# A change to a kernel

A Trainium2 kernel in raw Bass. Each change is traced through the code before it is run; then its result is given, and at the end why.

## The inputs

From the reference program:

~~~python
kernel_name = 'mk_adj_preln_d2_adj_64_d6db37'
_drawn_inputs = setup_inputs
def setup_inputs(seed: int = 0):
    np.random.seed(seed)
    _w = jnp.asarray
    def _rec_inputs():
        import jax
        import jax.numpy as jnp
        _gk = jax.random.key(seed)
        x = -0.0005207 + 1.001 * jax.random.normal(jax.random.fold_in(_gk, 1), (16, 1024, 64), jnp.float32)
        _w = (1.0 + jnp.arange(1024, dtype=jnp.float32)) ** -0.5
        _w = _w / _w.mean()
        _pij = jnp.clip(0.00390625 * _w[:, None] * _w[None, :], 0.0, 1.0)
        _a = jax.random.uniform(jax.random.fold_in(_gk, 2), (16, 1024, 1024)) < _pij
        _a = jnp.logical_or(_a, jnp.eye(1024, dtype=bool))
        _af = _a.astype(jnp.float32)
        _af = _af * jax.random.uniform(jax.random.fold_in(_gk, 3), (16, 1024, 1024), jnp.float32, 0.05, 1)
        adj = _af
        _nm = jnp.ones((16, 1024), dtype=bool)
        nodemask = _nm
        return x, adj, nodemask
    x, adj, nodemask = _rec_inputs()
    def _L0_gnn_setup():
        import jax, jax.numpy as jnp
        import numpy as np
        key = jax.random.key(seed)
        k1, k2 = jax.random.split(key)
        B, N, D = (8, 4096, 64)
        x = jax.random.normal(k1, (B, N, D), dtype=jnp.float32)
        A = jax.random.uniform(k2, (B, N, N), dtype=jnp.float32)
        return {'x': x, 'A': A}
    _L0_gnn_all = _L0_gnn_setup()
    _L0_gnn_in = {k: v for k, v in _L0_gnn_all.items() if k in ()}
    del _L0_gnn_all
    def _L1_gnn_setup():
        import jax, jax.numpy as jnp
        import numpy as np
        B, N, C, H = (8, 512, 64, 128)
        T, K = (10, 2)
        TAUS = (0.25, 0.5, 0.75)
        WTS = (0.25, 0.5, 0.25)
        EPS_GIN = 0.0
        AVG_DEG = 32.0
        key = jax.random.key(seed)
        ks = jax.random.split(key, 6)
        x = jax.random.normal(ks[0], (B, N, C), jnp.float32)
        u = jax.random.uniform(ks[1], (B, N, N))
        a = u < AVG_DEG / N
        adj = jnp.maximum(a, jnp.swapaxes(a, 1, 2)).astype(jnp.float32)
        mask = jax.random.bernoulli(ks[2], 0.9, (B, N))
        W1 = jax.random.normal(ks[3], (C, H), jnp.float32) / np.float32(np.sqrt(C))
        b1 = jnp.zeros((H,), jnp.float32)
        W2 = jax.random.normal(ks[4], (H, C), jnp.float32) / np.float32(np.sqrt(H))
        b2 = jnp.zeros((C,), jnp.float32)
        return {'x': x, 'adj': adj, 'mask': mask, 'W1': W1, 'b1': b1, 'W2': W2, 'b2': b2}
    _L1_gnn_all = _L1_gnn_setup()
    _L1_gnn_in = {k: v for k, v in _L1_gnn_all.items() if k in ('W1', 'b1', 'W2', 'b2', )}
    del _L1_gnn_all
    return {
        "x": x,
        "adj": adj,
        "nodemask": nodemask,
        "L1_gnn_W1": _L1_gnn_in["W1"],
        "L1_gnn_b1": _L1_gnn_in["b1"],
        "L1_gnn_W2": _L1_gnn_in["W2"],
        "L1_gnn_b2": _L1_gnn_in["b2"],
    }
def setup_inputs(seed=0):
    import zlib
    import numpy as np
    out = dict(_drawn_inputs(seed))
    spreads = {'L1_gnn_b1': (0.0, 0.1), 'L1_gnn_b2': (0.0, 0.1)}
    factors = {}
    for name, (base, spread) in spreads.items():
        noise = np.random.default_rng([zlib.crc32(name.encode()), seed]).standard_normal(out[name].shape)
        drawn = base * np.exp(spread * noise) if base else spread * noise
        out[name] = jnp.asarray(drawn.astype(out[name].dtype))
    for name, factor in factors.items():
        out[name] = (out[name] * factor).astype(out[name].dtype)
    return out
~~~

## The kernel

This version passes the check below. Parts that the changes do not touch are left out, as marked.

~~~python
import itertools
from collections import Counter
from contextlib import ExitStack
import concourse.bass as bass
from concourse import mybir
ALU = mybir.AluOpType
ACT = mybir.ActivationFunctionType
F32 = mybir.dt.float32
F16 = mybir.dt.float16
I32 = mybir.dt.int32
AX = mybir.AxisListType.X
B, N, C, H = 16, 1024, 64, 128
P = 128
T = N // P
NP = B // 2
TAUS = (0.25, 0.5, 0.75)
WTS = (0.25, 0.5, 0.25)
HSCALE = 4096.0
BIG = 1.0e9
NOMATCH = 9999.0
COLS = 512
CLAG, HEAD = 1, 10
ROW = N + 2 * C + 2 * C + 8
R_H1, R_X1, R_NV, R_NB, R_DST, R_MK = N, N + 2 * C, N + 4 * C, N + 4 * C + 2, N + 4 * C + 4, N + 4 * C + 6
FEAT = ROW - R_X1
BLOCKS = {"b2a": (1, 512, 256), "b2b": (0, 768, 256), "hub": (1, 0, 128), "b1": (0, 128, 384)}
LANES1 = [384, 384, 384, 384, 360, 208, 112, 48]
LANES2 = [512, 512, 352, 160]
CHUNKS = (
    [[("b2a", 1, 1, 256), ("b2a", 2, 1, 256)], [("b2a", 3, 1, 160), ("b2b", 1, 1, 256), ("b2b", 2, 1, 96)]]
    + [[("hub", d, 1, 128) for d in range(d0, min(d0 + 4, 16))] for d0 in (1, 5, 9, 13)]
    + [[("hub", 16, 16, 32)], [("hub", 32, 32, 8), ("hub", 64, 64, 2)]]
    + [[("b1", d, 1, LANES1[d])] for d in range(1, 5)] + [[("b1", d, 1, LANES1[d]) for d in range(5, 8)]])
OF = {"b2": [0, 1], "hub": list(range(2, 8)), "b1": list(range(8, 13))}
HUB_LANES = 184
HUB_LISTS = [(0, 56, 128), (16, 12, 32), (32, 46, 8), (48, 2, 8), (64, 54, 2), (80, 10, 2), (96, 44, 2), (112, 0, 2)]
HUB_PARTS = [(32, 96, 16), (8, 24, 32), (2, 6, 64), (0, 2, 128)]
IOTAS = {16: 0, 32: 512, 64: 768}
NETS = {
    "b1": [[(0, 1), (2, 3)], [(4, 5), (6, 7)], [(0, 2), (1, 3)], [(4, 6), (5, 7)], [(1, 2), (5, 6)],
# ... lines 41 to 43 left out
LANES = {"b1": LANES1, "b2": LANES2}
RANK0 = {"b1": 128, "b2": 512, "hub": 0}
COEFS = {
# ... lines 47 to 50 left out
CF_ID, CF_BIASQ, CF_WQ, CF_EPS, CF_LOW, CF_KEY, CF_DST, CF_CAP, CF_N = 0, 128, 131, 134, 135, 136, 144, 152, 160
(CH_ID, CH_2K, CH_4K, CH_ONE, CH_512, CH_OFF, CH_SEL) = range(7)
def merge_stages(n):
    p = 1
    while p < n:
        k = p
        while k >= 1:
            yield p, k
            k //= 2
        p *= 2
def stage_views(x, p, k):
    if k == p:
        v = x.rearrange("q (b h p) n -> q b h (p n)", h=2, p=p)
        return v[:, :, 0, :], v[:, :, 1, :], None
    c = 2 * p // k
    v = x.rearrange("q (b c k) n -> q b c (k n)", c=c, k=k)
    return v[:, :, 1:c - 1:2, :], v[:, :, 2:c:2, :], v[:, :, 0:c:c - 1, :]
HUB_STAGES = [(16, p, k) for p, k in merge_stages(16)]
# ... lines 69 to 71 left out
    def __init__(self):
        self.steps, self.nth, self.count = [], {}, Counter()
        self.bank, self.uses = {}, Counter()
        self.m_left = []
    def do(self, kind, *args):
        self.nth[kind, *args] = self.count[kind]
        self.count[kind] += 1
        self.steps.append((kind, *args))
    def use(self, ring, *key):
        self.bank[ring, *key] = self.uses[ring]
        self.uses[ring] += 1
def plan():
    pl = Plan()
    do, use = pl.do, pl.use
    def pause(n):
        for _ in range(n):
            yield
    def first_layer(g, b):
        results, counts = [], []
        for t in range(T):
            do("adj", g, b, t)
            counts.append(t)
            if len(counts) > CLAG:
                do("cnt", g, b, counts.pop(0))
            if results:
                do("res", g, b, results.pop())
            for hf in range(2):
                yield
                do("msg", g, b, t, hf)
            if t % 4 == 3:
                results.append(t - 3)
            yield
        do("res", g, b, results.pop())
        while counts:
            do("cnt", g, b, counts.pop(0))
        yield
    def number(g, b):
        do("thin", g, b)
        for t in range(T):
            do("abs", g, b, t)
            if t == 1:
                do("n1", g, b)
            if t == 5:
                do("hi", g, b)
            if t >= 2:
                do("rem", g, b, t - 2)
                yield
        do("dg", g, b)
        do("rem", g, b, T - 2)
        do("rem", g, b, T - 1)
        for ch in range(2):
            use("T", "key", g, b, ch)
        do("key", g, b)
        yield
        do("lo", g, b)
        yield
        for k in range(T):
            for ch in range(2):
                use("T", "sc", g, b, k, ch)
                do("sc", g, b, k, ch)
            do("cn", g, b, k)
            if k >= 1:
                do("sca", g, b, k - 1)
            yield
        do("sca", g, b, T - 1)
        do("ldf", g, b)
        yield
    def prepare(g):
        do("n0", g)
        yield
        for b in range(2):
            yield from first_layer(g, b)
            yield from number(g, b)
        do("lx", g + 1) if g + 1 < NP else None
        yield
    def fill(g, blk):
        _, r0, width = BLOCKS[blk]
        for rt in range(r0 // P, (r0 + width) // P):
            for b in range(2):
                do("ldr", g, b, rt)
        for rt in range(r0 // P, (r0 + width) // P):
            for b in range(2):
                use("T", "pos", g, b, rt)
                do("pos", g, b, rt)
                use("T", "turn", g, b, rt)
                do("turn", g, b, rt)
                yield
    def coefficients(g):
        for b in range(2):
            do("dgv", g, b)
            for ch in range(2):
                use("T", "nvr", g, b, ch)
                do("nvr", g, b, ch)
            yield
        for ch in range(2):
            use("T", "flg", g, ch)
            do("flg", g, ch)
        for b in range(2):
            for ch in range(2):
                do("co", g, b, ch)
                yield
        do("any", g)
    def gather(g, blk):
        to_mul, to_copy = [], []
        for c in OF[blk]:
            use("G", g, c)
            for half in range(2):
                do("gd", g, c, half)
                if to_copy:
                    copy(to_copy.pop())
                if to_mul:
                    do("gm", *to_mul[0])
                    to_copy.append(to_mul.pop())
                to_mul.append((g, c, half))
                yield
        if to_copy:
            copy(to_copy.pop())
        do("gm", *to_mul[0])
        copy(to_mul[0])
    def copy(a):
        if a[-1]:
            do("gc", *a[:2])
    def compare(g, blk):
        for i in range(len(NETS[blk])):
            do("cmp", g, blk, i)
            if i == len(NETS[blk]) - 4:
                rows(g, blk, 0)
            yield
    def rows(g, blk, i):
        use("S", g, blk, i)
        do("cr", g, blk, i)
    def weigh(g, blk):
        n = len(COEFS[blk])
        if blk == "hub":
            rows(g, blk, 0)
        for i in range(n):
            if i + 1 < n:
                rows(g, blk, i + 1)
            do("wm", g, blk, i)
            yield
        if blk == "hub":
            do("red", g)
        else:
            pl.m_left.append(("wz", pl.count["wz"]))
            yield
        do("wz", g, blk)
        yield
    def sort_hub(g, i0, i1):
        if i0 == 0:
            do("slf", g)
        for i in range(i0, i1):
            do("bat", g, i)
            yield
    def finish(g):
        do("ov", g)
        yield
        for ch in range(2):
            for b in range(2):
                use("T", "f1", g, b, ch)
                do("f1", g, b, ch)
            use("T", "f2", g, ch)
            do("f2", g, ch)
            yield
        for ch in range(2):
            pl.m_left.append(("mk", pl.count["mk"]))
            do("yt", g, ch)
            yield
            do("mk", g, ch)
            yield
        for b in range(2):
            do("out", g, b)
    def mix(*gens):
        total = max(n for n, _ in gens)
        done = [0] * len(gens)
        for i in range(total):
            for j, (n, gen) in enumerate(gens):
                while done[j] * total < (i + 1) * n:
                    next(gen, None)
                    done[j] += 1
            yield
        for _, gen in gens:
            yield from gen
    def chain(*gens):
        for gen in gens:
            yield from gen
    def run(gen):
        for _ in gen:
            pass
    do("start")
    do("lx", 0)
    run(prepare(0))
    run(fill(0, "b2a"))
    run(fill(0, "b2b"))
    tail = iter(())
    for g in range(NP):
        early = chain(
            mix((4, gather(g, "b2")), (10, tail)),
            fill(g, "hub"),
            mix((12, gather(g, "hub")),
                (10, chain(coefficients(g), compare(g, "b2"), fill(g, "b1"), weigh(g, "b2")))),
            mix((10, gather(g, "b1")), (14, sort_hub(g, 0, HEAD))),
        )
        late = chain(sort_hub(g, HEAD, len(HUB_STAGES)), compare(g, "b1"), weigh(g, "b1"), weigh(g, "hub"))
        work = chain(early, late)
        if g + 1 < NP:
            run(mix((100, work), (90, chain(prepare(g + 1), fill(g + 1, "b2a"), fill(g + 1, "b2b")))))
        else:
            run(work)
        tail = finish(g)
    run(tail)
    return pl
class Once:
    def __init__(self, e):
        self.e, self.had = e, {}
    def wait_ge(self, sem, value):
        if self.had.get(id(sem), 0) < value:
            self.e.wait_ge(sem, value)
            self.had[id(sem)] = value
class Tally:
    def __init__(self):
        self.n = 0
    def up(self):
        self.n += 1
        return 1
def program(nc, x_d, adj_d, adjt_d, mask_d, w1_d, b1_d, w2_d, b2_d, cf_d, ch_d, ci_d, cr_d, row_d, h1_d, out_d):
    with ExitStack() as ctx:
        def sb(name, shape, dt=F32):
            return ctx.enter_context(nc.sbuf_tensor(name, shape, dt))
        def sem(name):
            return ctx.enter_context(nc.semaphore(name))
        psT = ctx.enter_context(nc.psum_tensor("psT", [P, 2, 512], F32))
        ps = {k: ctx.enter_context(nc.psum_tensor("ps" + k, [P, 512], F32)) for k in ("L", "S0", "S1", "G0", "G1", "M")}
        X = sb("X", [P, 2, T, C])
        H0A = sb("H0A", [P, 2 * T, C + 1])
        XC = sb("XC", [P, 2 * T, C])
        HL = sb("HL", [P, 2, 3, T, C], F16)
        ADJ = sb("ADJ", [P, 2, N])
        ADJT = sb("ADJT", [P, 2, 4, P])
        NEI = sb("NEI", [P, T, N + 2], F16)
        RM = sb("RM", [P, T, N], F16)
        VR = sb("VR", [P, T, ROW], F16)
        RR = sb("RR", [P, 2, R_X1], F16)
        FR = sb("FR", [P, 4, T, FEAT], F16)
        POS = [sb("POSA", [P, 2, T, 384], F16), sb("POSB", [P, 2, T, 256], F16)]
        OHB = sb("OHB", [P, 2, 2, 4 * COLS], F16)
        HUB = sb("HUB", [P, 2 * 16 * HUB_LANES])
        WA = {"b1": sb("W8", [P, 10, 384]), "b2": sb("W4", [P, 5, 512])}
        Z = sb("Z", [P, 2, N])
        COEF = sb("COEF", [P, 2, N], F16)
        RQ = sb("RQ", [P, 2, 512], F16)
        HID = sb("HID", [P, 2, 512])
        DG = sb("DG", [P, T, P], F16)
        ROWS = sb("ROWS", [P, N], F16)
        ANY = sb("ANY", [1, NP])
        CF = sb("CF", [P, CF_N])
        CH = sb("CH", [P, 7, P], F16)
        CI = sb("CI", [P, 896], F16)
# ... lines 329 to 332 left out
        MK = sb("MK", [P, B * T], F16)
        ST = sb("ST", [P, 6, 2 * T])
        SK = sb("SK", [P, 8, T])
        RS = sb("RS", [P, T])
        IDX = sb("IDX", [P, 2, T], I32)
        FLC = sb("FLC", [P, 2, T], F16)
        FB = sb("FB", [P, 5])
        MARK = sb("MARK", [P, 1])
        idf = CF[:, CF_ID:CF_ID + P]
        idh = CH[:, CH_ID, :]
        MU8 = HID[:, 1, 0:P // 4].bitcast(mybir.dt.uint8)
        RED = HUB[:, 2 * 16 * HUB_LANES - P:2 * 16 * HUB_LANES]
        fl_row, id_row = ROWS[0:1, :], ROWS[32:33, :]
        hb = [HUB[:, 16 * HUB_LANES * i:16 * HUB_LANES * (i + 1)] for i in range(2)]
        def feat(v, at, w=1):
            return v[:, :, at:at + 2 * w].bitcast(F32)
        d_const, d_x, d_sca, d_feat, d_h1 = (sem(n) for n in ("d_const", "d_x", "d_sca", "d_feat", "d_h1"))
        d_adj, d_adjt, d_row, d_out = (
            [sem(f"{n}{i}") for i in range(2)] for n in ("d_adj", "d_adjt", "d_row", "d_out"))
        CONST = 11 * 16
        t_full, p_msg, p_gm, p_cr, p_ws, p_yt, p_mask = (
            sem(n) for n in ("t_full", "p_msg", "p_gm", "p_cr", "p_ws", "p_yt", "p_mask"))
        t_empty, g_empty, a_sd, a_sign, a_nei, a_rank, a_abs, a_hi, a_cn, a_cq, a_slf, a_ov, a_in = (
            sem(n) for n in ("t_empty", "g_empty", "a_sd", "a_sign", "a_nei", "a_rank", "a_abs", "a_hi", "a_cn", "a_cq",
                             "a_slf", "a_ov", "a_in"))
# ... lines 358 to 365 left out
        nth, bank, steps = pl.nth, pl.bank, pl.steps
        def t_use(*key):
            return bank["T", *key]
        def t_bank(u):
            return psT[:, u % 2, :]
        def count_before(kind, step):
            return sum(1 for s in steps[:steps.index(step)] if s[0] == kind)
        GATHERED = {(g, blk): 1 + max(nth["gm", g, c, 1] for c in OF[blk]) for g in range(NP) for blk in OF}
        ROWED = {g: 1 + max(nth[s] for s in steps if s[0] == "cr" and s[1] == g) for g in range(NP)}
        SUMMED = {(s[1], s[2]): 1 + i for i, s in enumerate(s for s in steps if s[0] == "wz" and s[2] != "hub")}
        WZED = {g: 1 + max(nth["wz", g, blk] for blk in OF) for g in range(NP)}
        FLAGS = 2 * 16
        def m_left(u):
            kind, k = pl.m_left[u]
            return {"wz": v_wz, "mk": v_fa}[kind], k + 1
        def positions(g, blk, half):
            _, r0, width = BLOCKS[blk]
            return max(t_use("turn", g, b, rt) for b in range(2) for rt in range(r0 // P, (r0 + width) // P)) + 1
        def turned(g, blk):
            return positions(g, blk, 0)
        def sync(e):
            w = Once(e)
            for kind, *a in steps:
                if kind == "start":
                    for dst, src in (
# ... lines 391 to 395 left out
                            (MU8, mask_d.rearrange("b (t p) -> (b t) p", p=P))):
                        e.dma_start(dst, src).then_inc(d_const, 16)
                elif kind == "lx":
                    g, = a
                    if g:
                        w.wait_ge(o_x1, 4 * g)
                    for i in range(2):
                        e.dma_start(X[:, i], x_d[2 * g + i].rearrange("(t p) c -> p t c", p=P)).then_inc(d_x, 16)
                elif kind == "adj":
                    g, b, t = a
                    n = nth["adj", g, b, t]
                    if n >= 2:
                        w.wait_ge(a_sign, n - 1)
                    e.dma_start(ADJ[:, n % 2, :], adj_d[2 * g + b, t * P:t * P + P, :]).then_inc(d_adj[n % 2], 16)
                    for hf in range(2):
                        if n:
                            w.wait_ge(p_msg, 2 * n + hf - 1)
                        e.dma_start(ADJT[:, hf], adjt_d[2 * g + b, t, :, 4 * hf:4 * hf + 4]).then_inc(d_adjt[hf], 16)
                elif kind == "lo":
                    g, b = a
                    w.wait_ge(v_h1, 2 * g + b + 1)
                    e.dma_start(h1_d[2 * g + b].rearrange("(t p) c -> p t c", p=P), feat(VR, R_H1, C)).then_inc(d_h1, 16)
                elif kind == "ldf":
                    g, b = a
                    w.wait_ge(d_sca, 128 * (2 * g + b + 1))
                    if g >= 2:
                        w.wait_ge(d_out[g % 2], 256 * (g // 2))
                    n0 = (2 * g + b) * N
                    e.dma_start(FR[:, (2 * g + b) % 4].bitcast(I32), row_d[n0:n0 + N, R_X1 // 2:ROW // 2].rearrange("(t p) f -> p t f", p=P)
                                ).then_inc(d_feat, 16)
                elif kind == "ldr":
                    g, b, rt = a
                    n = nth["ldr", g, b, rt]
                    w.wait_ge(d_sca, 128 * (2 * g + b + 1))
                    if n >= 2:
                        w.wait_ge(t_full, t_use("turn", *filled[n - 2]) + 1)
                    n0 = (2 * g + b) * N + rt * P
                    e.dma_start(RR[:, n % 2].bitcast(I32), row_d[n0:n0 + P, 0:R_X1 // 2]).then_inc(d_row[n % 2], 16)
            w.wait_ge(d_out[0], 128 * NP)
            w.wait_ge(d_out[1], 128 * NP)
            w.wait_ge(d_h1, 16 * B)
        filled = [tuple(s[1:]) for s in steps if s[0] == "ldr"]
        def tensor(e):
            w = Once(e)
            m_use = 0
            def t_free(*key):
                u = t_use(*key)
                if u >= 2:
                    w.wait_ge(t_empty, u - 1)
                return t_bank(u)
            def messages(g, b, t, hf):
                w.wait_ge(d_adjt[hf], 16 * (nth["adj", g, b, t] + 1))
                w.wait_ge(v_h0, g + 1)
                if t % 4 == 0 and hf == 0:
# ... lines 450 to 455 left out
            def keys(g, b):
                w.wait_ge(v_dg, 2 * g + b + 1)
                for ch in range(2):
                    o = t_free("key", g, b, ch)
                    for j in range(4):
                        e.matmul(o[:, j * P:j * P + P], CH[:, CH_512, :], DG[:, 4 * ch + j, :], start=(j == 0),
                                 stop=False, skip_group_check=True)
                    e.matmul(o, CH[32:33, CH_ONE, :], id_row[:, 512 * ch:512 * ch + 512], start=False, stop=True,
                             skip_group_check=True).then_inc(t_full, 1)
# ... lines 465 to 478 left out
            def positions_up(g, b, rt):
                n = nth["ldr", g, b, rt]
                w.wait_ge(d_row[n % 2], 16 * (n // 2 + 1))
                o = t_free("pos", g, b, rt).bitcast(F16)
                for k in range(T):
                    m = e.transpose(o[:, k * P:k * P + P], RR[:, n % 2, k * P:k * P + P], idh)
                m.then_inc(t_full, 1)
            def turn(g, b, rt):
                n = nth["ldr", g, b, rt]
                o = t_free("turn", g, b, rt)
                h1 = RR[:, n % 2, R_H1:R_H1 + 2 * C].bitcast(F32)
                e.matmul(o[C * b:C * b + C, 0:P], h1, idf, start=True, stop=True).then_inc(t_full, 1)
            def valid_rows(g, b, ch):
                w.wait_ge(v_dgv, 2 * g + b + 1)
                o = t_free("nvr", g, b, ch)
                for j in range(4):
                    m = e.matmul(o[:, j * P:j * P + P], CH[:, CH_ONE, :], DG[:, 4 * ch + j, :], start=(j == 0),
                                 stop=(j == 3), skip_group_check=True)
                m.then_inc(t_full, 1)
            def flags(g, ch):
                w.wait_ge(o_flag, 2 * (g + 1))
                o = t_free("flg", g, ch)
                for j in range(4):
                    for b in range(2):
                        m = e.matmul(o[0:32, j * P:j * P + P], FLC[:, b, 4 * ch + j:4 * ch + j + 1].to_broadcast([P, 32]),
                                     idh, start=(j == 0 and b == 0), stop=(j == 3 and b == 1), skip_group_check=True)
                m.then_inc(t_full, 1)
            def gather(g, c, half):
                u, n = bank["G", g, c], nth["gd", g, c, half]
                bk, cols = ps[f"G{u % 2}"], sum(nd * nn for _, _, nd, nn in CHUNKS[c])
                w.wait_ge(v_oh, n + 1)
                w.wait_ge(v_lo, 2 * (g + 1))
                if half == 0 and u >= 2:
                    w.wait_ge(g_empty, u - 1)
                for kk in range(4):
                    k = 4 * half + kk
                    for part in range(2):
                        for b in range(2):
                            m = e.matmul(bk[C * b:C * b + C, 0:cols], HL[:, part, (2 * g + b) % 3, k, :],
                                         OHB[:, n % 2, b, kk * cols:kk * cols + cols],
                                         start=(k == 0 and part == 0), stop=(k == T - 1 and part == 1),
                                         skip_group_check=True)
                m.then_inc(p_gm, 1)
# ... lines 522 to 563 left out
            def first_product(g, b, ch):
                w.wait_ge(v_ov, g + 1)
                o = t_free("f1", g, b, ch)
                e.matmul(o, W1[C * b:C * b + C, :], Z[C * b:C * b + C, g % 2, 512 * ch:512 * ch + 512], start=True,
                         stop=True).then_inc(t_full, 1)
            def second_product(g, ch):
                o = t_free("f2", g, ch)
                for b in range(2):
                    w.wait_ge(t_empty, t_use("f1", g, b, ch) + 1)
                    m = e.matmul(o[C * b:C * b + C, :], W2[:, :], HID[:, b, :], start=True, stop=True,
                                 skip_group_check=True)
                m.then_inc(t_full, 1)
            def turn_back(g, ch):
                w.wait_ge(t_empty, t_use("f2", g, ch) + 1)
                if m_use:
                    w.wait_ge(*m_left(m_use - 1))
                for j in range(4):
                    at = 512 * ch + j * P
                    m = e.transpose(ps["M"][:, j * P:j * P + P], Z[:, g % 2, at:at + P], idf)
                m.then_inc(p_yt, 1)
# ... lines 584 to 617 left out
        MOVES, FINAL = {}, {}
        for blk, spares in (("b1", 3), ("b2", 2)):
# ... lines 620 to 633 left out
        def scalar(e):
            w, own = Once(e), Tally()
            def deviation(n):
                w.wait_ge(v_var, n + 1)
                e.activation(ST[:, 3, :], ST[:, 2, :], ACT.Sqrt, bias=CF[:, CF_EPS:CF_EPS + 1],
                             scale=1.0 / C).then_inc(a_sd, 1)
# ... lines 640 to 650 left out
            def distance(g, b, t):
                w.wait_ge(o_thin, 2 * g + b + 1)
                e.activation(RM[:, t, :], VR[:, t, 0:N], ACT.Abs, bias=SK[:, 3, t:t + 1]).then_inc(a_abs, 1)
            def rank(g, b):
# ... lines 655 to 658 left out
                for t in range(T):
                    w.wait_ge(a_rank, (T - 1) * (2 * g + b) + t - 1) if t > 1 else None
                    m = e.activation(DG[:, 4 * (t % 2):4 * (t % 2) + 4, :].rearrange("p t c -> p (t c)").bitcast(
                        mybir.dt.int8), psT[:, :, :].rearrange("p i c -> p (i c)"), ACT.Sign, bias=SK[:, 5, t:t + 1],
                        accum_out=RS[:, t:t + 1])
                    if t < T - 1:
                        m.then_inc(a_rank, 1)
                m.then_inc(t_empty, 2)
            def high_parts(g, b):
                w.wait_ge(v_h1, 2 * g + b + 1)
                if 2 * g + b >= 3:
                    w.wait_ge(p_gm, max(GATHERED[(2 * g + b - 3) // 2, blk] for blk in OF))
                e.activation(HL[:, 0, (2 * g + b) % 3], feat(VR, R_H1, C), ACT.Copy, scale=HSCALE).then_inc(a_hi, 1)
            def coded(g, b, k, ch):
                u = t_use("sc", g, b, k, ch)
                w.wait_ge(t_full, u + 1)
                e.activation(VR[:, k, 512 * ch:512 * ch + 512], t_bank(u), ACT.Relu,
                             bias=CF[:, CF_LOW:CF_LOW + 1]).then_inc(t_empty, 1)
            def valid(g, b, k):
                w.wait_ge(t_empty, t_use("sc", g, b, k, 1) + 1)
                e.activation(NEI[:, k, 2:N + 2], VR[:, k, 0:N], ACT.Sign,
                             accum_out=feat(VR, R_NV)[:, k, :]).then_inc(a_cn, 1)
            def positions_down(g, b, rt):
                u = t_use("pos", g, b, rt)
                blk, = [n for n, (_, r0, width) in BLOCKS.items() if r0 <= rt * P < r0 + width]
                area, r0, _ = BLOCKS[blk]
                before = {"b2a": (g - 1, "hub"), "b2b": (g - 1, "b1"), "hub": (g, "b2"), "b1": (g, "b2")}[blk]
                w.wait_ge(t_full, u + 1)
                if before[0] >= 0:
                    w.wait_ge(p_gm, GATHERED[before])
                e.activation(POS[area][:, b, :, rt * P - r0:rt * P - r0 + P],
                             t_bank(u).bitcast(F16).rearrange("p (k n) -> p k n", n=P), ACT.Copy).then_inc(t_empty, 1)
            def turned_down(g, b, rt):
                u = t_use("turn", g, b, rt)
                w.wait_ge(t_full, u + 1)
                if g >= 2:
                    w.wait_ge(p_yt, 2 * (g - 1))
                e.activation(Z[C * b:C * b + C, g % 2, rt * P:rt * P + P], t_bank(u)[C * b:C * b + C, 0:P],
                             ACT.Copy, scale=HSCALE).then_inc(t_empty, 1)
            def counts(g, b, ch):
                u = t_use("nvr", g, b, ch)
                w.wait_ge(t_full, u + 1)
                if g:
                    w.wait_ge(p_cr, ROWED[g - 1])
                e.activation(COEF[:, b, 512 * ch:512 * ch + 512], t_bank(u), ACT.Copy).then_inc(t_empty, 1)
            def flag_row(g, ch):
                u = t_use("flg", g, ch)
                w.wait_ge(t_full, u + 1)
                if g:
                    w.wait_ge(v_ov, g)
                    w.wait_ge(a_ov, g)
                e.activation(fl_row[:, 512 * ch:512 * ch + 512], t_bank(u)[0:1, :], ACT.Copy).then_inc(t_empty, 1)
            def coefficients(g, b, ch):
                co = COEF[:, b, 512 * ch:512 * ch + 512]
                parts = (RQ[:, 0, :], RQ[:, 1, :], co)
                w.wait_ge(t_empty, t_use("nvr", g, b, ch) + 1)
                if nth["co", g, b, ch]:
                    w.wait_ge(o_coef, nth["co", g, b, ch])
                for q, o in enumerate(parts):
                    if q == 2:
                        w.wait_ge(a_in, own.n)
                    e.activation(o, co, ACT.Abs, scale=TAUS[q], bias=CF[:, CF_BIASQ + q:CF_BIASQ + q + 1]).then_inc(
                        a_in, own.up())
                w.wait_ge(a_in, own.n)
                for q, o in enumerate(parts):
                    last = e.activation(o, o, ACT.Relu, scale=-WTS[q], bias=CF[:, CF_WQ + q:CF_WQ + q + 1])
                last.then_inc(a_cq, 1)
            def out_of_g(g, c):
                u = bank["G", g, c]
                bk = ps[f"G{u % 2}"]
                w.wait_ge(p_gm, nth["gm", g, c, 1] + 1)
                blk, = [n for n, cs in OF.items() if c in cs]
                if g:
                    if blk == "hub":
                        w.wait_ge(v_ov, g)
                    else:
                        w.wait_ge(p_ws, SUMMED[g - 1, blk])
                at = 0
                for piece, d0, nd, nn in CHUNKS[c]:
# ... lines 738 to 749 left out
                    at += nd * nn
                last.then_inc(g_empty, 1)
            def hub_self(g):
                w.wait_ge(t_empty, turned(g, "hub"))
                if g:
                    w.wait_ge(v_ov, g)
                e.activation(hb[0][:, 56:56 + P], Z[:, g % 2, 0:P], ACT.Copy).then_inc(a_slf, 1)
            def hidden(g, b, ch):
                u = t_use("f1", g, b, ch)
                w.wait_ge(t_full, u + 1)
                if ch:
                    w.wait_ge(t_full, t_use("f2", g, 0) + 1)
                elif g:
                    w.wait_ge(o_fin, 2 * g)
                e.activation(HID[:, b, :], t_bank(u), ACT.Relu, bias=B1[:, 0:1]).then_inc(t_empty, 1)
            def biased(g, ch):
                u = t_use("f2", g, ch)
                w.wait_ge(t_full, u + 1)
                e.activation(Z[:, g % 2, 512 * ch:512 * ch + 512], t_bank(u), ACT.Identity,
                             bias=B2[:, 0:1]).then_inc(t_empty, 1)
# ... lines 770 to 836 left out
        def vector(e):
# ... lines 838 to 857 left out
            def first_norm(g, n):
                w.wait_ge(d_x, 32 * (g + 1))
                if g:
                    w.wait_ge(p_msg, 4 * T * g)
                    w.wait_ge(o_x1, 4 * g)
                h0 = H0A[:, :, 0:C]
                norm(n, X[:, :, :, :].rearrange("p b t c -> p (b t) c"), XC[:, :, :], h0, h0, v_h0)
            def second_norm(g, b, n):
                w.wait_ge(o_x1, 4 * g + 2 * (b + 1))
                w.wait_ge(d_h1, 16 * (2 * g + b)) if 2 * g + b else None
                norm(n, feat(VR, R_X1, C), XC[:, T * b:T * b + T, :], XC[:, T * (1 - b):T * (2 - b), :],
                     feat(VR, R_H1, C), v_h1)
            def low_parts(g, b):
                w.wait_ge(a_hi, 2 * g + b + 1)
                s_ = (2 * g + b) % 3
                e.scalar_tensor_tensor(out=HL[:, 1, s_], in0=feat(VR, R_H1, C), scalar=HSCALE, in1=HL[:, 0, s_],
                                       op0=ALU.mult, op1=ALU.subtract).then_inc(v_lo, 1)
# ... lines 875 to 887 left out
            def count(g, b, t):
                gb = 2 * g + b
                w.wait_ge(o_diag, nth["adj", g, b, t] + 1)
                w.wait_ge(v_pad, 1)
                if gb:
                    w.wait_ge(d_sca, 128 * gb)
                e.tensor_tensor_scan(VR[:, t, 0:N], NEI[:, t, 2:N + 2], NEI[:, t, 1:N + 1], 0.0, ALU.add,
                                     ALU.add).then_inc(v_cum, 1)
            def removed(g, b, t):
                rm = RM[:, t, :]
                w.wait_ge(a_abs, nth["abs", g, b, t] + 1)
                e.tensor_scalar(rm, rm, SK[:, 4, t:t + 1], -4096.0, ALU.is_equal, ALU.mult).then_inc(v_rem, 1)
            def diagonals(col, step, done):
                before = [s for s in steps[:steps.index(step)] if s[0] in ("dg", "dgv")]
                if before:
                    kind, g, b = before[-1]
                    if kind == "dg":
                        w.wait_ge(t_empty, t_use("key", g, b, 1) + 1)
                    else:
                        w.wait_ge(t_full, t_use("nvr", g, b, 1) + 1)
                e.tensor_tensor(DG[:, :, :], idh.unsqueeze(1).to_broadcast([P, T, P]),
                                col.unsqueeze(2).to_broadcast([P, T, P]), ALU.mult).then_inc(done, 1)
            def one_hots(g, c, half):
# ... lines 911 to 914 left out
                for b in range(2):
                    oh = OHB[:, n % 2, b, 0:4 * cols].rearrange("p (k c) -> p k c", k=4)
                    at = 0
                    for piece, d0, nd, nn in CHUNKS[c]:
                        w.wait_ge(t_empty, positions(g, piece, half))
                        pos = POS[BLOCKS[piece][0]][:, b, 4 * half:4 * half + 4, 0:nn]
                        if nd == 1:
# ... lines 922 to 928 left out
                                    [P, 4, nd, nn]), ALU.is_equal)
                        at += nd * nn
                last.then_inc(v_oh, 1)
            def compare(g, blk, i):
                wa, r0 = WA[blk], RANK0[blk]
                if i == 0:
                    w.wait_ge(g_empty, bank["G", g, OF[blk][-1]] + 1)
                    w.wait_ge(t_empty, max(turned(g, x) for x in BLOCKS if x.startswith(blk)))
                    if g:
                        w.wait_ge(p_ws, SUMMED[g - 1, blk])
                for hi, lo, top, dst, nn in MOVES[blk, i]:
                    a = Z[:, g % 2, r0:r0 + nn] if hi is None else wa[:, hi, 0:nn]
                    w.wait_ge(v_in, max(done.get((blk, s_), 0) for s_ in (hi, lo, dst)))
                    e.tensor_tensor(wa[:, dst, 0:nn], a, wa[:, lo, 0:nn], ALU.min).then_inc(v_in, own.up())
                    done[blk, dst], done[blk, hi] = own.n, own.n
                for hi, lo, top, dst, nn in MOVES[blk, i]:
                    a = Z[:, g % 2, r0:r0 + nn] if hi is None else wa[:, hi, 0:nn]
                    w.wait_ge(v_in, max(done.get((blk, s_), 0) for s_ in (hi, top)))
                    e.tensor_tensor(wa[:, top, 0:nn], a, wa[:, lo, 0:nn], ALU.max).then_inc(v_in, own.up())
                    done[blk, lo], done[blk, top] = own.n, own.n
            def weigh(g, blk, i):
                bk = ps[f"S{bank['S', g, blk, i] % 2}"]
                w.wait_ge(p_cr, nth["cr", g, blk, i] + 1)
                if blk == "hub":
                    part, d0, nd = COEFS[blk][i]
                    v = hub_part(part)[:, d0:d0 + nd, :]
                    w.wait_ge(v_in, ends[g])
                    e.tensor_tensor(v, v, bk[:, 0:nd * v.shape[2]].rearrange("p (d n) -> p d n", n=v.shape[2]),
                                    ALU.mult).then_inc(v_wm, 1)
                    return
                at = 0
                for d, nn in COEFS[blk][i]:
                    v = WA[blk][:, FINAL[blk][d], 0:nn]
                    w.wait_ge(v_in, done[blk, FINAL[blk][d]])
                    last = e.tensor_tensor(v, v, bk[:, at:at + nn], ALU.mult)
                    at += nn
                last.then_inc(v_wm, 1)
            def lists(buf, at, size, lanes):
                return buf[:, at:at + size * lanes].rearrange("p (d n) -> p d n", n=lanes)
# ... lines 968 to 971 left out
            def hub_part(part):
                return (L16[0][:, :, 88:184], L32[0][:, :, 20:44], L64[1][:, :, 4:10], L128[0])[part]
# ... lines 974 to 1000 left out
            def add_up(g):
                w.wait_ge(v_wm, 1 + max(nth[s] for s in steps if s[0] == "wm" and s[1:3] == (g, "hub")))
                for part, (r0, nn, _) in enumerate(HUB_PARTS):
                    last = e.tensor_reduce(RED[:, r0:r0 + nn], hub_part(part).rearrange("p d n -> p n d"), AX, ALU.add)
                last.then_inc(v_red, 1)
# ... lines 1006 to 1016 left out
            def masked(g, ch):
                mk = FR[:, 2 * (g % 2):2 * (g % 2) + 2, 4 * ch:4 * ch + 4, R_MK - R_X1:R_MK - R_X1 + 2].bitcast(F32)
                w.wait_ge(p_yt, 2 * g + ch + 1)
                w.wait_ge(t_full, t_use("f2", g, 1) + 1)
                e.tensor_tensor(HID[:, ch, :].rearrange("p (t b c) -> p t b c", b=2, c=C),
                                ps["M"][:, :].rearrange("p (t b c) -> p t b c", b=2, c=C),
                                mk.rearrange("p b t o -> p t b o").to_broadcast([P, 4, 2, C]), ALU.mult).then_inc(v_fa, 1)
# ... lines 1024 to 1029 left out
                def link(ins):
                    ins.then_inc(f_l, 1)
                    e.wait_ge(f_l, 1)
                    e.sem_clear(f_l)
# ... lines 1034 to 1085 left out
            for kind, *a in steps:
# ... lines 1087 to 1104 left out
                elif kind == "dg":
                    g, b = a
                    w.wait_ge(o_thin, 2 * g + b + 1)
                    diagonals(SK[:, 0, :], ("dg", g, b), v_dg)
                elif kind == "dgv":
                    g, b = a
                    w.wait_ge(d_feat, 16 * (2 * g + b + 1))
                    diagonals(feat(FR[:, (2 * g + b) % 4], R_NV - R_X1)[:, :, 0], ("dgv", g, b), v_dgv)
                elif kind == "any":
                    g, = a
                    w.wait_ge(t_empty, t_use("flg", g, 1) + 1)
                    e.tensor_reduce(ANY[0:1, g:g + 1], fl_row, AX, ALU.add).then_inc(v_any, 1)
                elif kind == "gd":
# ... lines 1118 to 1132 left out
        def gpsimd(e):
            w, own = Once(e), Tally()
            def no_loops(g, b, t):
                nd0 = NEI[:, t, 2 + t * P:2 + t * P + P]
                w.wait_ge(a_nei, nth["adj", g, b, t] + 1)
                e.tensor_tensor(nd0, nd0, CH[:, CH_OFF, :], ALU.mult).then_inc(o_diag, 1)
            def thin(g, b):
# ... lines 1140 to 1169 left out
                w.wait_ge(o_in, own.n)
                e.tensor_scalar(at, at, NOMATCH, None, ALU.add).then_inc(o_thin, 1)
            def index(g, b):
                gb = 2 * g + b
                w.wait_ge(t_empty, t_use("key", g, b, 1) + 1)
                e.tensor_scalar(IDX[:, gb % 2, :], RS[:, :], 0.5, 0.5 * (N - 1) + N * gb, ALU.mult, ALU.add).then_inc(
                    o_idx, 1)
            def update(g, b, t0):
                gb = 2 * g + b
                w.wait_ge(v_l, nth["res", g, b, t0] + 1)
                if gb:
                    w.wait_ge(d_sca, 128 * gb)
                e.tensor_tensor(feat(VR, R_X1, C)[:, t0:t0 + 4, :], X[:, b, t0:t0 + 4, :],
                                XC[:, T * b + t0:T * b + t0 + 4, :], ALU.add).then_inc(o_x1, 1)
            def scatter(g, b, t):
                gb = 2 * g + b
                w.wait_ge(a_cn, nth["cn", g, b, t] + 1)
                w.wait_ge(v_h1, gb + 1)
                w.wait_ge(o_x1, 2 * (gb + 1))
                w.wait_ge(o_thin, gb + 1)
                w.wait_ge(o_idx, gb + 1)
                e.indirect_dma_start(row_d[:, :], bass.IndirectOffsetOnAxis(ap=IDX[:, gb % 2, t:t + 1], axis=0),
                                     VR[:, t, :].bitcast(I32), None).then_inc(d_sca, 16)
            def over(g, b):
                gb = 2 * g + b
                w.wait_ge(d_feat, 16 * (gb + 1))
                if g:
                    w.wait_ge(o_flag, gb - 1)
                    w.wait_ge(t_full, t_use("flg", g - 1, 1) + 1)
                e.tensor_tensor(SK[:, 6 + b, :], feat(FR[:, gb % 4], R_NB - R_X1)[:, :, 0], CF[:, CF_CAP:CF_CAP + T],
                                ALU.subtract).then_inc(o_in, own.up())
                w.wait_ge(o_in, own.n)
                e.tensor_scalar(FLC[:, b, :], SK[:, 6 + b, :], 0.0, None, ALU.is_gt).then_inc(o_flag, 1)
            def add_coefficients(g, b, ch):
                co = COEF[:, b, 512 * ch:512 * ch + 512]
                w.wait_ge(a_cq, nth["co", g, b, ch] + 1)
                e.tensor_tensor(co, co, RQ[:, 0, :], ALU.add).then_inc(o_in, own.up())
                w.wait_ge(o_in, own.n)
                e.tensor_tensor(co, co, RQ[:, 1, :], ALU.add).then_inc(o_coef, 1)
            def finished(g, ch):
                x1 = FR[:, 2 * (g % 2):2 * (g % 2) + 2, 4 * ch:4 * ch + 4, 0:2 * C].bitcast(F32)
                w.wait_ge(v_fa, 2 * g + ch + 1)
                e.tensor_tensor(x1, x1, HID[:, ch, :].rearrange("p (t b c) -> p b t c", b=2, c=C), ALU.add).then_inc(
                    o_fin, 1)
            def put(g, b):
                fr = FR[:, (2 * g + b) % 4]
                w.wait_ge(o_fin, 2 * (g + 1))
                for rt in range(T):
                    dst = fr[:, rt, R_DST - R_X1:R_DST - R_X1 + 2].bitcast(I32)
                    e.indirect_dma_start(out_d, bass.IndirectOffsetOnAxis(ap=dst, axis=0),
                                         fr[:, rt, 0:2 * C].bitcast(F32), None).then_inc(d_out[g % 2], 16)
# ... lines 1221 to 1242 left out
        def _(e):
            tensor(e)
        @block.scalar
        def _(e):
            scalar(e)
        @block.vector
        def _(e):
            vector(e)
        @block.gpsimd
        def _(e):
            gpsimd(e)
        @block.sync
        def _(e):
            sync(e)
# ... lines 1257 to 1289 left out
def kernel(x, adj, nodemask, L1_gnn_W1, L1_gnn_b1, L1_gnn_W2, L1_gnn_b2):
# ... lines 1291 to 1301 left out
    for name, a in given.items():
        a = np.ascontiguousarray(a)
        arrays[f"in_{name}"] = a
        args.append(nc.dram_tensor(f"in_{name}", a.shape, mybir.dt.from_np(a.dtype),
                                   kind="ExternalInput").ap())
    rows = nc.dram_tensor("rows", (B * N, ROW // 2), I32, kind="Internal").ap()
    h1 = nc.dram_tensor("h1", (B, N, C), F32, kind="Internal").ap()
    out = nc.dram_tensor("out_0", (B * N, C), F32, kind="ExternalOutput").ap()
# ... lines 1310 to 1313 left out
~~~

## The check

Each version is built for the chip and then run in the instruction-level simulator with its race detector on. The run must end, and the outputs must be finite and agree with the reference within bounds. A version can fail by a data race, a semaphore race, a deadlock, NaN or inf, wrong values, a read of memory that it has not written, or a refusal by the build. The simulator fills memory that was never written with NaN and refuses most reads of bytes that still belong to an earlier tile. The race detector takes semaphore waits and drains, with what follows from them, as order. Queue order serves between TensorE's matmuls and transposes, except in the row-tile case below; on another engine it does not order a compute instruction's write after an earlier compute instruction's read, whatever the distance. It also counts as data races, when nothing orders them, two engines on one PSUM bank and 32-partition quadrant, reads included; two matmuls from different row tiles of one tiling mode into one bank and quadrant; and two Pool instructions in which different Q7 cores both read or both write the same 16 partitions, the cores being counted from each operand's start partition. A wait on an engine's compute instruction covers its earlier compute instructions. Most reads of SBUF or PSUM bytes last written under another tensor's name are refused, padding included.

## Change 1, to the kernel above

~~~diff
--- before.py
+++ after.py
@@ -19,19 +19,20 @@
 BIG = 1.0e9
 NOMATCH = 9999.0
 COLS = 512
-CLAG, HEAD = 1, 10
+CLAG, HEAD, MAIN, AHEAD, AHEAD0 = 1, 10, 100, 100, 150
 ROW = N + 2 * C + 2 * C + 8
 R_H1, R_X1, R_NV, R_NB, R_DST, R_MK = N, N + 2 * C, N + 4 * C, N + 4 * C + 2, N + 4 * C + 4, N + 4 * C + 6
 FEAT = ROW - R_X1
-BLOCKS = {"b2a": (1, 512, 256), "b2b": (0, 768, 256), "hub": (1, 0, 128), "b1": (0, 128, 384)}
+BLOCKS = {"b1": (0, 128, 384), "hub": (1, 0, 128), "b2a": (0, 512, 256), "b2b": (1, 768, 256)}
 LANES1 = [384, 384, 384, 384, 360, 208, 112, 48]
 LANES2 = [512, 512, 352, 160]
 CHUNKS = (
-    [[("b2a", 1, 1, 256), ("b2a", 2, 1, 256)], [("b2a", 3, 1, 160), ("b2b", 1, 1, 256), ("b2b", 2, 1, 96)]]
+    [[("b1", d, 1, LANES1[d])] for d in range(1, 5)] + [[("b1", d, 1, LANES1[d]) for d in range(5, 8)]]
     + [[("hub", d, 1, 128) for d in range(d0, min(d0 + 4, 16))] for d0 in (1, 5, 9, 13)]
     + [[("hub", 16, 16, 32)], [("hub", 32, 32, 8), ("hub", 64, 64, 2)]]
-    + [[("b1", d, 1, LANES1[d])] for d in range(1, 5)] + [[("b1", d, 1, LANES1[d]) for d in range(5, 8)]])
-OF = {"b2": [0, 1], "hub": list(range(2, 8)), "b1": list(range(8, 13))}
+    + [[("b2a", 1, 1, 256), ("b2a", 2, 1, 256)], [("b2a", 3, 1, 160)], [("b2b", 1, 1, 256), ("b2b", 2, 1, 96)]])
+OF = {"b1": [0, 1, 2, 3, 4], "hub": [5, 6, 7, 8, 9, 10], "b2a": [11, 12], "b2b": [13]}
+GROUPS = {"b1": "b1", "hub": "hub", "b2a": "b2", "b2b": "b2"}
 HUB_LANES = 184
 HUB_LISTS = [(0, 56, 128), (16, 12, 32), (32, 46, 8), (48, 2, 8), (64, 54, 2), (80, 10, 2), (96, 44, 2), (112, 0, 2)]
 HUB_PARTS = [(32, 96, 16), (8, 24, 32), (2, 6, 64), (0, 2, 128)]
@@ -111,7 +112,7 @@
             do("abs", g, b, t)
             if t == 1:
                 do("n1", g, b)
-            if t == 5:
+            if t == 5 and b == 0:
                 do("hi", g, b)
             if t >= 2:
                 do("rem", g, b, t - 2)
@@ -123,7 +124,8 @@
             use("T", "key", g, b, ch)
         do("key", g, b)
         yield
-        do("lo", g, b)
+        if b == 0:
+            do("lo", g, b)
         yield
         for k in range(T):
             for ch in range(2):
@@ -134,15 +136,15 @@
                 do("sca", g, b, k - 1)
             yield
         do("sca", g, b, T - 1)
-        do("ldf", g, b)
         yield
-    def prepare(g):
-        do("n0", g)
-        yield
-        for b in range(2):
-            yield from first_layer(g, b)
-            yield from number(g, b)
-        do("lx", g + 1) if g + 1 < NP else None
+    def prepare(g, b):
+        if b == 0:
+            do("n0", g)
+            yield
+        yield from first_layer(g, b)
+        yield from number(g, b)
+        if b == 1 and g + 1 < NP:
+            do("lx", g + 1)
         yield
     def fill(g, blk):
         _, r0, width = BLOCKS[blk]
@@ -157,6 +159,8 @@
                 do("turn", g, b, rt)
                 yield
     def coefficients(g):
+        for b in range(2):
+            do("ldf", g, b)
         for b in range(2):
             do("dgv", g, b)
             for ch in range(2):
@@ -251,30 +255,53 @@
             yield
         for _, gen in gens:
             yield from gen
+    def second_parts(g):
+        do("hi", g, 1)
+        yield
+        do("lo", g, 1)
+        yield
     def chain(*gens):
         for gen in gens:
             yield from gen
     def run(gen):
         for _ in gen:
             pass
+    def prepared():
+        for g in range(NP):
+            for b in range(2):
+                for _ in prepare(g, b):
+                    yield (g, b)
+        while True:
+            yield (NP + 9, 0)
+    stream = prepared()
+    left = [None]
+    def until(g, b):
+        while True:
+            if left[0] is None:
+                left[0] = next(stream)
+            if left[0] > (g, b):
+                return
+            left[0] = None
+            yield
     do("start")
     do("lx", 0)
-    run(prepare(0))
-    run(fill(0, "b2a"))
-    run(fill(0, "b2b"))
+    run(chain(until(0, 1), second_parts(0), fill(0, "b1"), fill(0, "hub"), until(1, 0)))
     tail = iter(())
     for g in range(NP):
-        early = chain(
-            mix((4, gather(g, "b2")), (10, tail)),
-            fill(g, "hub"),
-            mix((12, gather(g, "hub")),
-                (10, chain(coefficients(g), compare(g, "b2"), fill(g, "b1"), weigh(g, "b2")))),
-            mix((10, gather(g, "b1")), (14, sort_hub(g, 0, HEAD))),
-        )
-        late = chain(sort_hub(g, HEAD, len(HUB_STAGES)), compare(g, "b1"), weigh(g, "b1"), weigh(g, "hub"))
-        work = chain(early, late)
+        run(mix(
+            (100, chain(
+                mix((10, gather(g, "b1")), (10, tail)),
+                mix((12, gather(g, "hub")), (14, chain(coefficients(g), compare(g, "b1")))),
+                fill(g, "b2a"),
+                mix((4, gather(g, "b2a")), (6, chain(pause(1), sort_hub(g, 0, 6)))),
+                fill(g, "b2b"),
+                mix((2, gather(g, "b2b")), (4, sort_hub(g, 6, HEAD))))),
+            (AHEAD, until(g + 1, 1))))
+        work = chain(
+            weigh(g, "b1"), sort_hub(g, HEAD, len(HUB_STAGES)), compare(g, "b2"), weigh(g, "b2"), weigh(g, "hub"))
         if g + 1 < NP:
-            run(mix((100, work), (90, chain(prepare(g + 1), fill(g + 1, "b2a"), fill(g + 1, "b2b")))))
+            run(mix((100, work), (AHEAD, chain(
+                second_parts(g + 1), fill(g + 1, "b1"), fill(g + 1, "hub"), until(g + 2, 0)))))
         else:
             run(work)
         tail = finish(g)
@@ -346,9 +373,9 @@
         hb = [HUB[:, 16 * HUB_LANES * i:16 * HUB_LANES * (i + 1)] for i in range(2)]
         def feat(v, at, w=1):
             return v[:, :, at:at + 2 * w].bitcast(F32)
-        d_const, d_x, d_sca, d_feat, d_h1 = (sem(n) for n in ("d_const", "d_x", "d_sca", "d_feat", "d_h1"))
-        d_adj, d_adjt, d_row, d_out = (
-            [sem(f"{n}{i}") for i in range(2)] for n in ("d_adj", "d_adjt", "d_row", "d_out"))
+        d_const, d_x, d_sca, d_h1 = (sem(n) for n in ("d_const", "d_x", "d_sca", "d_h1"))
+        d_adj, d_adjt, d_row, d_out, d_feat = (
+            [sem(f"{n}{i}") for i in range(2)] for n in ("d_adj", "d_adjt", "d_row", "d_out", "d_feat"))
         CONST = 11 * 16
         t_full, p_msg, p_gm, p_cr, p_ws, p_yt, p_mask = (
             sem(n) for n in ("t_full", "p_msg", "p_gm", "p_cr", "p_ws", "p_yt", "p_mask"))
@@ -373,7 +400,7 @@
         GATHERED = {(g, blk): 1 + max(nth["gm", g, c, 1] for c in OF[blk]) for g in range(NP) for blk in OF}
         ROWED = {g: 1 + max(nth[s] for s in steps if s[0] == "cr" and s[1] == g) for g in range(NP)}
         SUMMED = {(s[1], s[2]): 1 + i for i, s in enumerate(s for s in steps if s[0] == "wz" and s[2] != "hub")}
-        WZED = {g: 1 + max(nth["wz", g, blk] for blk in OF) for g in range(NP)}
+        WZED = {g: 1 + max(nth["wz", g, blk] for blk in RANK0) for g in range(NP)}
         FLAGS = 2 * 16
         def m_left(u):
             kind, k = pl.m_left[u]
@@ -418,11 +445,13 @@
                 elif kind == "ldf":
                     g, b = a
                     w.wait_ge(d_sca, 128 * (2 * g + b + 1))
+                    if g:
+                        w.wait_ge(d_feat[b], 16 * g)
                     if g >= 2:
                         w.wait_ge(d_out[g % 2], 256 * (g // 2))
                     n0 = (2 * g + b) * N
                     e.dma_start(FR[:, (2 * g + b) % 4].bitcast(I32), row_d[n0:n0 + N, R_X1 // 2:ROW // 2].rearrange("(t p) f -> p t f", p=P)
-                                ).then_inc(d_feat, 16)
+                                ).then_inc(d_feat[b], 16)
                 elif kind == "ldr":
                     g, b, rt = a
                     n = nth["ldr", g, b, rt]
@@ -682,7 +711,7 @@
                 u = t_use("pos", g, b, rt)
                 blk, = [n for n, (_, r0, width) in BLOCKS.items() if r0 <= rt * P < r0 + width]
                 area, r0, _ = BLOCKS[blk]
-                before = {"b2a": (g - 1, "hub"), "b2b": (g - 1, "b1"), "hub": (g, "b2"), "b1": (g, "b2")}[blk]
+                before = {"b1": (g - 1, "b2a"), "hub": (g - 1, "b2b"), "b2a": (g, "b1"), "b2b": (g, "hub")}[blk]
                 w.wait_ge(t_full, u + 1)
                 if before[0] >= 0:
                     w.wait_ge(p_gm, GATHERED[before])
@@ -727,7 +756,7 @@
                 u = bank["G", g, c]
                 bk = ps[f"G{u % 2}"]
                 w.wait_ge(p_gm, nth["gm", g, c, 1] + 1)
-                blk, = [n for n, cs in OF.items() if c in cs]
+                blk, = [GROUPS[n] for n, cs in OF.items() if c in cs]
                 if g:
                     if blk == "hub":
                         w.wait_ge(v_ov, g)
@@ -932,8 +961,8 @@
             def compare(g, blk, i):
                 wa, r0 = WA[blk], RANK0[blk]
                 if i == 0:
-                    w.wait_ge(g_empty, bank["G", g, OF[blk][-1]] + 1)
-                    w.wait_ge(t_empty, max(turned(g, x) for x in BLOCKS if x.startswith(blk)))
+                    w.wait_ge(g_empty, bank["G", g, OF["b1" if blk == "b1" else "b2b"][-1]] + 1)
+                    w.wait_ge(t_empty, max(turned(g, x) for x in BLOCKS if GROUPS[x] == blk))
                     if g:
                         w.wait_ge(p_ws, SUMMED[g - 1, blk])
                 for hi, lo, top, dst, nn in MOVES[blk, i]:
@@ -1108,7 +1137,7 @@
                     diagonals(SK[:, 0, :], ("dg", g, b), v_dg)
                 elif kind == "dgv":
                     g, b = a
-                    w.wait_ge(d_feat, 16 * (2 * g + b + 1))
+                    w.wait_ge(d_feat[b], 16 * (g + 1))
                     diagonals(feat(FR[:, (2 * g + b) % 4], R_NV - R_X1)[:, :, 0], ("dgv", g, b), v_dgv)
                 elif kind == "any":
                     g, = a
@@ -1192,7 +1221,7 @@
                                      VR[:, t, :].bitcast(I32), None).then_inc(d_sca, 16)
             def over(g, b):
                 gb = 2 * g + b
-                w.wait_ge(d_feat, 16 * (gb + 1))
+                w.wait_ge(d_feat[b], 16 * (g + 1))
                 if g:
                     w.wait_ge(o_flag, gb - 1)
                     w.wait_ge(t_full, t_use("flg", g - 1, 1) + 1)
~~~

### Trace

1. The hunks, in order.
   - Constants: `MAIN`, `AHEAD`, `AHEAD0` are added. `BLOCKS` moves b2a to POSA and b2b to POSB. `CHUNKS` is reordered to 14 entries. `OF` splits b2, and `GROUPS` is new.
   - `number`: `hi` and `lo` are kept only for b=0, and `ldf` is removed.
   - `prepare(g, b)` handles one half.
   - `coefficients` issues `ldf`.
   - `second_parts`, `prepared` and `until` are new, and the main loop is rewritten.
   - `d_feat` becomes two semaphores.
   - `WZED` runs over `RANK0`.
   - The sync `ldf` gains a wait.
   - The `before` map, the blk of `out_of_g`, the waits of `compare`, and the waits of `dgv` and `over` change.

2. Chunk arithmetic. b1 is c=0..4 (384, 384, 384, 360, 368 columns). hub is 5..10. b2a is 11 (512) and 12 (160), and b2b is 13 (352). Rank-2 lanes come to 256+256, 256+96 and 160, which equals `LANES2[1:]`. Every chunk fits one 512-column fp32 bank and the 4*512 columns of OHB.

3. Can POS be overwritten while one_hots still reads it? POSA (384 wide) holds b1(g), then b2a(g), then b1(g+1). POSB (256 wide) holds hub(g), b2b(g), hub(g+1). The map makes b2a wait for `GATHERED[g,"b1"]`, b2b for `(g,"hub")`, b1 for `(g-1,"b2a")` and hub for `(g-1,"b2b")`. A finished gather matmul waited `v_oh`, so the one-hots that read POS are done. Each awaited gather is emitted before its fill: fill b2a follows the b1 and hub gathers, and fill(g+1) lies in the second run, after all gathers of g. Closed.

4. The stream order. `until(0,1)` consumes (0,0) and (0,1) and stops when the stream yields (1,0); by then `n0(1)` has been emitted. `second_parts(0)`, the fills and all of (1,0) follow. Iteration g does (g+1,1) in its first run, and `second_parts(g+1)`, the fills and (g+2,0) in its second. For g=7 the stream yields (17,0) and `until` returns.

5. HL slots. gb=0,1,2 take slots 0,1,2 without a wait. gb=3, that is hi(1,1), takes slot 0 and waits `GATHERED[0, blk]` for all blocks. It is emitted in the second run of g=0, after those gathers. gb=4 takes slot 1, last used by gb=1, waits for the same pair, and is emitted later in that run. hi and lo keep the order (0,0),(0,1),(1,0),(1,1), so the counts of `a_hi`, `v_lo` and `d_h1` still mean the same.

6. VR's h1 columns are now read late for b=1. Does second_norm(g+1,0) overwrite them first? `second_parts(g)` precedes all of (g+1,0) except n0. The Vector's low_parts waits `a_hi`, so the Scalar read is done, and second_norm waits `d_h1 >= 16*(2g+b)`, so the store is done. In between only n0 runs, which writes XC and H0A, not VR. The low_parts read itself is followed on the same engine by norm, and the count steps come between.

7. n0(g+1) now comes before lo(g,1), whose `a_hi` wait used to cover the end of second_norm(g,1). Can n0 write XC while that norm's last instruction still reads it? Body lines of norm are left out. The centred value depends on a fresh sum, and a same-engine dependency needs a wait on that sum, as the Trainium skill's Vector page says of read-after-write. A wait on a later Vector instruction covers the earlier ones. What can be seen points to order; the exact lines cannot be seen. `first_norm` itself waits `o_x1 >= 4g` and `p_msg`, which settles the update and message readers.

8. Can sync block? fill emits all its `ldr` first, and ldr n waits for the turn of ldr n-2, which is emitted later. For fill(g,"b2a") there are four: the third waits turn 0, the fourth turn 1. The other generator may put an `adj` between turn 0 and turn 1; its load sits behind the fourth ldr in the sync queue. If that adj's `msg` also came before turn 1, Tensor would wait on sync and sync on Tensor. The outer mix is 100 to 100, and fill yields once per turn, so one segment of the stream falls between two turns. first_layer's segments are adj, msg 0, msg 1, with a yield between each, so an adj put there has its msg after turn 1. Turn 1's `t_free` needs only turn 0's evacuation, which Scalar meets before the adj. fill b2b also has four `ldr`; where `sc` steps fall between its turns, turn 1 waits for their evacuation too, which needs no later load. The six-ldr fill b1 is chained before `until(g+2,0)`, and `work` has no sync steps. No cycle forms.

9. FR and `d_feat`. ldf(g,b) writes slot (2g+b)%4, last used by g-2. It waits `d_out[g%2] >= 256*(g//2)`: 256 at g=2, which is 2*8*16 from put(0), emitted in the first run of g=1. Each put follows `o_fin`, hence masked and the earlier Vector reads. The new wait `d_feat[b] >= 16*g` leaves one load in flight per semaphore. dgv and over wait `16*(g+1)`, which only their own load can complete. masked follows dgv of both halves on Vector; the dispatch of over is left out.

10. DG and the T banks. dgv and nvr are now interleaved with number(g+1,1). dg and key have no yield between them, nor have dgv and its two nvr. `diagonals` waits the previous key's `t_empty` or the previous nvr's `t_full`. Every `use("T")` sits directly beside its `do`, so bank order and step order agree.

11. W8 and W4. out_of_g waits `SUMMED[g-1, blk]` with blk mapped to "b1" or "b2", which are the keys of wz. compare(b1) waits the `g_empty` of c=4, compare(b2) that of c=13. turned covers b1 alone, or b2a and b2b together. Sorted values in W8 stay untouched until weigh(b1) in `work`.

12. One new overlap: gather(g,"b1") runs beside finish(g-1), so W8 may be written before `v_ov` reaches g. The hub copy still waits `v_ov`, as does slf. Whether overflow uses W8 as scratch lies in left-out lines, and it is not guessed at.

13. Z and M. fill(g+1) writes Z[(g+1)%2] after `p_yt >= 2*g`, both turn-backs of g-1, emitted in the first run of g. M passes from mk of the tail to wz in `work`, in `m_left` order. The tail ends with its mix, before the flags, which wait `v_ov`.

14. Weighing. No printed line gives a fault. The riskiest access is the late hi(g,1) read of VR with its HL write, closed by `w.wait_ge(p_gm, max(GATHERED[...]))` and by low_parts' `a_hi` wait before the next second_norm. What stays open is unseen: norm's own waits, overflow's scratch, and any use of the old key "b2" in left-out lines. The forecast is a pass, with a data race as the next likeliest outcome.

Verdict before the run: it passes the check (chance of passing: 77 in 100).

### Result

The version passed the check.

## Why change 1 passed

A near version failed with a semaphore race:

~~~text
SemaphoreRace: DVE (I-15253) waits for semaphore $103 d_feat >= 16, which can be met by SP (I-30682) (incremented it to 16) and also by SP (I-30683) (incremented it to 32): on hardware the wait may pass after either.
~~~

From that version to this one (the hunks that bear on the fault; 4 others are left out):

~~~diff
--- before.py
+++ after.py
@@ -369,7 +374,7 @@
         def feat(v, at, w=1):
             return v[:, :, at:at + 2 * w].bitcast(F32)
-        d_const, d_x, d_sca, d_feat, d_h1 = (sem(n) for n in ("d_const", "d_x", "d_sca", "d_feat", "d_h1"))
-        d_adj, d_adjt, d_row, d_out = (
-            [sem(f"{n}{i}") for i in range(2)] for n in ("d_adj", "d_adjt", "d_row", "d_out"))
+        d_const, d_x, d_sca, d_h1 = (sem(n) for n in ("d_const", "d_x", "d_sca", "d_h1"))
+        d_adj, d_adjt, d_row, d_out, d_feat = (
+            [sem(f"{n}{i}") for i in range(2)] for n in ("d_adj", "d_adjt", "d_row", "d_out", "d_feat"))
         CONST = 11 * 16
         t_full, p_msg, p_gm, p_cr, p_ws, p_yt, p_mask = (
@@ -441,9 +446,11 @@
                     g, b = a
                     w.wait_ge(d_sca, 128 * (2 * g + b + 1))
+                    if g:
+                        w.wait_ge(d_feat[b], 16 * g)
                     if g >= 2:
                         w.wait_ge(d_out[g % 2], 256 * (g // 2))
                     n0 = (2 * g + b) * N
                     e.dma_start(FR[:, (2 * g + b) % 4].bitcast(I32), row_d[n0:n0 + N, R_X1 // 2:ROW // 2].rearrange("(t p) f -> p t f", p=P)
-                                ).then_inc(d_feat, 16)
+                                ).then_inc(d_feat[b], 16)
                 elif kind == "ldr":
                     g, b, rt = a
@@ -1131,5 +1138,5 @@
                 elif kind == "dgv":
                     g, b = a
-                    w.wait_ge(d_feat, 16 * (2 * g + b + 1))
+                    w.wait_ge(d_feat[b], 16 * (g + 1))
                     diagonals(feat(FR[:, (2 * g + b) % 4], R_NV - R_X1)[:, :, 0], ("dgv", g, b), v_dgv)
                 elif kind == "any":
@@ -1215,5 +1222,5 @@
             def over(g, b):
                 gb = 2 * g + b
-                w.wait_ge(d_feat, 16 * (gb + 1))
+                w.wait_ge(d_feat[b], 16 * (g + 1))
                 if g:
                     w.wait_ge(o_flag, gb - 1)
~~~

The place most likely to break was the `FR` load. This change takes `do("ldf", g, b)` out of `number` and issues both halves back to back in `coefficients`. In the near version both loads raised one `d_feat`, and the vector engine waited for `16 * (2 * g + b + 1)`. The message names a DVE wait for 16 that SP I-30682 (to 16) or SP I-30683 (to 32) can meet; the waiter is likely `dgv` of g=0, b=0. No wait kept the second load behind the first load's completion.

Here each half has its own `d_feat[b]`, and both `dgv` and `over` wait for `16 * (g + 1)`. Within one half, sync runs `w.wait_ge(d_feat[b], 16 * g)` before load g. So only one load per semaphore is in flight, and each threshold belongs to one load. At g=1 sync waits for 16 before issuing the load that reaches 32.

The deciding rule is in the message. The Trainium skill's DMA page backs it: engines finish independently, so two DMAs in flight on one semaphore can fill a count before either has fully landed, and its advice is one semaphore per in-flight slot. The original kernel issued the two loads a whole `first_layer` and `number` apart. What ordered them there is not fully printed.

On a chip. No chip run of this version is shown, and a pass in the simulator leaves that open.

The trace in hindsight. The forecast was right. Step 9 decided it: "one load in flight per semaphore". Step 6 has two faults. "In between only n0 runs": between `n1` and `hi` of (g,1) the rest of `number` runs too, with `coded` and `valid` writing other `VR` columns. "the count steps come between" orders nothing, since queue distance does not order a write after a read. The order comes from `update` waiting `v_l`, likely a later Vector increment, before `second_norm` waits `o_x1`. Step 10 names the wrong neighbour: `coefficients(g)` starts after the ten yields of the first inner mix, while the stream is still in `first_layer(g + 1, 1)`, which lasts about 25 yields; its point about `DG` and the banks stands. Steps 7 and 12 rested on left-out lines of norm and overflow; the pass settles both for this simulator run.

To carry over. When a change moves two DMA loads next to each other, check whether they raise one semaphore and whether a wait on the first load's count stands before the second is issued; if neither separates them, the lower threshold can be met by either load.
